# A change to a kernel

A Trainium2 kernel in Tile. Each change is traced through the code before it is run; then its result is given, and at the end why.

## The inputs

The reference program's inputs, by name, type and shape:

~~~text
x: float32 [1250, 512]
src: int32 [21250]
dst: int32 [21250]
edge_attr_64: float32 [21250, 64]
L0_gnn_Wq: float32 [512, 2048]
L0_gnn_bq: float32 [2048]
L0_gnn_Wk: float32 [512, 2048]
L0_gnn_bk: float32 [2048]
L0_gnn_Wv: float32 [512, 2048]
L0_gnn_bv: float32 [2048]
L0_gnn_Wskip: float32 [512, 2048]
L0_gnn_bskip: float32 [2048]
L0_gnn_Wlin: float32 [2048, 512]
L0_gnn_blin: float32 [512]
L0_gnn_gamma: float32 [512]
L0_gnn_beta: float32 [512]
L0_ffn_gate_w: float32 [4, 512]
L0_ffn_thr_w: float32 [1, 512]
L0_ffn_fc1_w: float32 [4, 512, 512]
L0_ffn_lora_A: float32 [4, 512, 16]
L0_ffn_lora_B: float32 [4, 16, 512]
L0_ffn_fc2_w: float32 [4, 512, 512]
L1_gnn_u: float32 [1, 16]
L1_gnn_W1: float32 [576, 1024]
L1_gnn_b1: float32 [1024]
L1_gnn_W2: float32 [1024, 512]
L1_gnn_b2: float32 [512]
L1_ffn_Wq: float32 [512, 512]
L1_ffn_bq: float32 [512]
L1_ffn_Wk: float32 [512, 512]
L1_ffn_bk: float32 [512]
L1_ffn_Wv: float32 [512, 512]
L1_ffn_bv: float32 [512]
L1_ffn_Wo: float32 [512, 512]
L1_ffn_bo: float32 [512]
L1_ffn_g1: float32 [512]
L1_ffn_beta1: float32 [512]
L1_ffn_g2: float32 [512]
L1_ffn_beta2: float32 [512]
L1_ffn_Wg: float32 [512, 8]
L1_ffn_bg: float32 [8]
L1_ffn_W1: float32 [8, 512, 256]
L1_ffn_b1: float32 [8, 256]
L1_ffn_W2: float32 [8, 256, 512]
L1_ffn_b2: float32 [8, 512]
~~~

## The kernel

This version passes the check below. Parts that the changes do not touch are left out, as marked.

~~~python
import math
from contextlib import ExitStack
import concourse.bass as bass
import concourse.tile as tile
from concourse import mybir
from concourse._compat import with_exitstack
from concourse.bass import ds
from concourse.masks import make_identity
F32 = mybir.dt.float32
F16 = mybir.dt.float16
I32 = mybir.dt.int32
AF = mybir.ActivationFunctionType
OP = mybir.AluOpType
AX = mybir.AxisListType
PSUM = bass.MemoryType.PSUM
DRAM = bass.MemoryType.DRAM
P = 128
N = 1250
D = 512
NB = 10
NP = NB * P
# ... lines 22 to 25 left out
WR = 16
NW = NP // WR
WC = 3
# ... lines 29 to 31 left out
NG = NW // 2
# ... lines 33 to 35 left out
BIG = 1e30
EPS = 1e-5
SA = 4.0
SW = 32.0
SP = 4096.0
# ... lines 41 to 46 left out
def body(ctx: ExitStack, tc: tile.TileContext, A, out, dbg=None):
# ... lines 48 to 51 left out
    dram = ctx.enter_context(tc.tile_pool(name="dram", bufs=1, space=DRAM))
    psum_es = ctx.enter_context(ExitStack())
    psum = psum_es.enter_context(tc.tile_pool(name="psum", bufs=2, space=PSUM))
    small = ctx.enter_context(tc.tile_pool(name="small", bufs=4))
    def bank(tag, name):
        return psum.tile([P, 512], F32, name=name, tag=tag, bufs=2)
    def split(hi, lo, src, scale):
        first = nc.scalar.activation(hi, src, AF.Copy, scale=float(scale))
        nc.vector.scalar_tensor_tensor(lo, src, float(scale), hi, op0=OP.mult, op1=OP.subtract)
        return first
# ... lines 62 to 68 left out
    def split_bias(hi, lo, src, bias):
        nc.scalar.activation(hi, src, AF.Identity, bias=bias)
        nc.vector.scalar_tensor_tensor(lo, src, bias, hi, op0=OP.add, op1=OP.subtract)
    def split_relu(hi, lo, src):
        nc.scalar.activation(hi, src, AF.Relu)
        nc.vector.scalar_tensor_tensor(lo, src, 0.0, hi, op0=OP.max, op1=OP.subtract)
    def mm3(ps, lh, ll, rh, rl, start, stop):
        nc.tensor.matmul(ps, lh, rh, start=start, stop=False)
        nc.tensor.matmul(ps, lh, rl, start=False, stop=False)
        nc.tensor.matmul(ps, ll, rh, start=False, stop=stop)
    minus_half = consts.tile([P, 1], F32)
    nc.vector.memset(minus_half, -0.5)
    def ln_stats(src, eps, tag, n=P):
        st = small.tile([P, 6], F32, name="st", tag=tag + "st")
        nc.vector.bn_stats(st[:n], src)
        mv = small.tile([P, 2], F32, name="mv", tag=tag + "mv")
        nc.vector.bn_aggr(mv[:n], st[:n])
        ve = small.tile([P, 1], F32, name="ve", tag=tag + "ve")
        nc.vector.tensor_scalar(ve[:n], mv[:n, 1:2], float(eps), None, op0=OP.add)
        rs = small.tile([P, 1], F32, name="rs", tag=tag + "rs")
        nc.gpsimd.tensor_tensor(rs[:n], ve[:n], minus_half[:n], op=OP.pow)
        return mv[:n, 0:1], rs[:n]
    def layernorm(dst, src, eps, tag, n=P):
        mu, rs = ln_stats(src, eps, tag, n)
        nc.vector.tensor_scalar(dst, src, mu, rs, op0=OP.subtract, op1=OP.mult)
    def norm_affine(dst, src, gamma, add, eps, tag, n=P, tmp=None):
        mu, rs = ln_stats(src, eps, tag, n)
        tmp = dst if tmp is None else tmp
        nc.vector.scalar_tensor_tensor(tmp, src, mu, gamma, op0=OP.subtract, op1=OP.mult)
        nc.vector.scalar_tensor_tensor(dst, tmp, rs, add, op0=OP.mult, op1=OP.add)
# ... lines 99 to 234 left out
    def fold(x, s, es):
# ... lines 236 to 239 left out
        tmp = wes.enter_context(tc.tile_pool(name="ftmp", bufs=1, side="right"))
        fes = wes.enter_context(ExitStack())
        one = fes.enter_context(tc.tile_pool(name="f1", bufs=1))
        two = fes.enter_context(tc.tile_pool(name="f2", bufs=2))
        man = wes.enter_context(ExitStack())
        man.enter_context(tc.manual_schedule())
        loaded, pieces = [], []
        live = Ctx()
        live.n = 0
# ... lines 249 to 258 left out
        def piece():
            assert not full()
            w, r, k, n, eye = loaded.pop(0)
            if w.t is None:
                w.t = spl.tile([P, 2, 4, D], F16, name="wspl", tag="spl")
                live.n += 1
            if eye:
                for q in range(n):
                    c = k + q
                    nc.vector.tensor_tensor(r[:, q, c * P:(c + 1) * P], r[:, q, c * P:(c + 1) * P], ident, op=OP.add)
            split(w.t[:, 0, k:k + n], w.t[:, 1, k:k + n], r[:, :n], SW)
            w.done = k + n
            ahead()
# ... lines 272 to 284 left out
        def columns():
# ... lines 286 to 291 left out
            bb = one.tile([P, 4, 4], F32, name="bb")
# ... lines 293 to 325 left out
        def norm_rows(b):
# ... lines 327 to 331 left out
            if b > 0:
                yr = two.tile([P, 2, D], F16, name="yr", bufs=3)
# ... lines 334 to 356 left out
        def alone(b):
# ... lines 358 to 362 left out
            nc.vector.scalar_tensor_tensor(ut, pr[:, :4], 1.0 / (SA * SW * math.sqrt(D)), x.cst, op0=OP.mult, op1=OP.add)
# ... lines 364 to 369 left out
        def rows(wl, h, brow):
            pb = bank("S", "pbr")
# ... lines 372 to 383 left out
        for k in range(4):
            for w, n in zip(qk[0], ("wqT", "wkT")):
                pieces.append((w, A[n], 0, k, 1, False))
# ... lines 387 to 396 left out
        next(ew)
# ... lines 398 to 401 left out
        def st():
            norm_stats(next(stats))
        def nr():
            norm_rows(next(norms))
        def ed():
            next(ew)
        def wi():
            next(wins)
# ... lines 410 to 413 left out
        for c, beside in enumerate(((st,), (ed, st), (columns,), (piece,))):
# ... lines 415 to 419 left out
        run(piece)
        for i in range(4):
            split(G[0][:, 0, i], G[0][:, 1, i], pgs[i], 1.0 / SW)
        vecs(*qk[0], 0)
        retire(*qk[0])
        beside = {1: ((piece, st), (piece, st), (piece, st), (piece, st), (st, st, st, norm_scales)),
                  2: ((wi, piece), (norm_shifts, piece, nr), (piece, nr, wi), (piece, nr), (nr, nr, ed)),
                  3: ((piece, nr), (piece, nr), (piece, nr), (piece, nr), (nr, nr, lora))}
        run(piece, piece, ed, wi, st)
# ... lines 429 to 453 left out
        split(cf[:, 0], cf[:, 1], pc[:64], 1.0 / SW)
# ... lines 455 to 460 left out
        nc.vector.tensor_scalar(brow, brow, SA * SW, None, op0=OP.mult)
        blocks = iter(range(NB))
        def more():
            if len(loaded) and not full():
                piece()
            b = next(blocks, None)
# ... lines 467 to 473 left out
        for q in range(4):
            s.tnext(q)
            piece()
        psk = [bank(t, "psk") for t in ("t", "t", "z", "z")]
        for h in range(4):
# ... lines 479 to 481 left out
            if h == 1:
                for g in range(2):
                    s.turn(g)
# ... lines 485 to 498 left out
        for i in range(4):
            split(x.sk[:, 0, i], x.sk[:, 1, i], psk[i], 1.0 / SW)
        split(x.brs[:, 0], x.brs[:, 1], brow, 1.0)
        wes.close()
    def counts(tmp, b, gsrc):
        cn = tmp.tile([P, 1], F32, name="cn")
        nc.vector.tensor_scalar(cn, gsrc[:, 2 * EA:], 1.0, None, op0=OP.max)
        nc.vector.reciprocal(cn, cn)
# ... lines 507 to 510 left out
        bb = slice(b * P, (b + 1) * P)
        nc.vector.tensor_tensor(gsrc[:, :EA], gsrc[:, :EA], gsrc[:, EA:2 * EA], op=OP.add)
        gh = tmp.tile([P, P], F16, name="gh")
        nc.scalar.activation(gh[:, :EA], gsrc[:, :EA], AF.Copy, scale=cn)
        nc.vector.scalar_tensor_tensor(gh[:, EA:], gsrc[:, :EA], cn, gh[:, :EA], op0=OP.mult, op1=OP.subtract)
        nc.sync.dma_start(ghd[bb, :], gh)
# ... lines 517 to 533 left out
    EPA = EPS * (SA * SW) ** 2
    def sparse(es, x):
# ... lines 536 to 539 left out
        U = one.tile([P, NG], F32, name="U")
# ... lines 541 to 545 left out
        TT = [one.tile([P, 2, 4, 8, WR, 4], F16, name="TT0")]
        xts = s.xts = [one.tile([P, 8, P], F16, name=f"xts{i}") for i in range(3)]
        XG = []
# ... lines 549 to 565 left out
        def load_u():
            uv = ud.rearrange("(g w d) h -> w (d h) g", w=2, d=WR)
            for w in range(2):
                nc.sync.dma_start(U[w * 64:w * 64 + 64], uv[w])
        def load_dst(b, slot=None):
# ... lines 571 to 579 left out
        def turn(g):
            nc.sync.dma_start_transpose(XT[g % 2].rearrange("p w c k e -> p (w c k) e"), XG[g % 4][:WP].rearrange("p w c n -> p (w c n)"))
        def tnext(q):
# ... lines 583 to 592 left out
            for m in range(4):
                h, j = divmod(4 * k + m, 4)
                src = ps[:, m * P:(m + 1) * P].rearrange("p (w d) -> p w d", d=WR)
                split_bias(t[:, 0, j, :, :, h], t[:, 1, j, :, :, h], src, TB[:, h, j:j + 1])
        def soft(g):
            t = TT[g // 4 % 2]
            ps = bank("S", "pS")
# ... lines 600 to 606 left out
            nc.vector.tensor_scalar(pe, DB[g % 2], rid[:, g:g + 1], -BIG, op0=OP.not_equal, op1=OP.mult)
            mx = small.tile([P, 1], F32, name="mx")
            nc.vector.tensor_tensor_reduce(pe, ps[:, :WE], pe, op0=OP.add, op1=OP.max, scale=1.0, scalar=-BIG, accum_out=mx)
            nm = small.tile([P, 1], F32, name="nm")
            nc.vector.tensor_scalar(nm, mx, -SC, 1e20, op0=OP.mult, op1=OP.min)
            eb = small.tile([P, 1], F32, name="eb")
            uu = U[:, g:g + 1]
            nc.vector.tensor_scalar(eb, nm, uu, uu, op0=OP.subtract, op1=OP.add)
            den = small.tile([P, 1], F32, name="den")
            nc.scalar.activation(pe, pe, AF.Exp, bias=eb, scale=SC, accum_out=den)
            rc = small.tile([P, 1], F32, name="rc")
            nc.vector.tensor_scalar(den, den, 1e-30, 1.0 / SP, op0=OP.max, op1=OP.mult)
            nc.vector.reciprocal(rc, den)
            p2 = ph
            pv = pe.rearrange("p (c e) -> p c e", c=WC)
            nc.scalar.activation(p2[:, 0, :, :WP], pv, AF.Copy, scale=rc)
            nc.vector.scalar_tensor_tensor(p2[:, 1, :, :WP], pv, rc, p2[:, 0, :, :WP], op0=OP.mult, op1=OP.subtract)
        def turn_p(g):
            nc.sync.dma_start_transpose(PTT[g % 2].rearrange("p a c n -> p (a c) n"), ph.rearrange("p a c n -> p (a c n)"))
        def loop():
            with ExitStack() as es:
                one = es.enter_context(tc.tile_pool(name="l1", bufs=1))
                two = es.enter_context(tc.tile_pool(name="l2", bufs=2))
                es.enter_context(tc.manual_schedule())
                XG.append(one.tile([P, 2, WC, 2 * D], F16, name="xg3"))
                TT.append(one.tile([P, 2, 4, 8, WR, 4], F16, name="TT1"))
# ... lines 633 to 635 left out
                def zgroup(g):
                    pt = PTT[g % 2]
                    ps = bank("z", "pz")
                    for c in range(WC):
                        for a, k in ((0, 0), (0, 1), (1, 0)):
                            for w in range(2):
                                ww = slice(w * 64, w * 64 + 64)
# ... lines 643 to 645 left out
                    split(ZR[g][:, 0], ZR[g][:, 1], ps, 1.0 / SP)
                def turn_z(g):
                    nc.sync.dma_start_transpose(ZT[g // 4 % 2][:, :, g % 4], ZR.pop(g).rearrange("p a n -> p (a n)"))
# ... lines 649 to 653 left out
                def outpart(b, h):
# ... lines 655 to 660 left out
                    if h == 3:
                        biases(ps, GT.pop(b), x.brs)
                        nc.gpsimd.tensor_tensor(FIN[b], FIN[b], bet, op=OP.add)
                def last(b):
                    ps, OUT[b] = PO.pop(b), FIN.pop(b)
                    norm_affine(OUT[b], ps, gam, OUT[b], EPA, "a", tmp=ps)
                def put(b):
                    nc.sync.dma_start(xad[b * P:(b + 1) * P, :], OUT.pop(b))
# ... lines 669 to 672 left out
                at = one.tile([P, AC, 2 * EA + 1], F16, name="at")
                nc.vector.memset(at[:, :, 2 * EA:], 1.0)
                WI, WA, RV, GT, OD = {}, {}, {}, {}, {}
                def attr_load(q):
# ... lines 677 to 680 left out
                    if k == 0:
                        RV[b] = nc.sync.value_load(x.sta[0:1, b:b + 1], min_val=0, max_val=E - w * P)
                        WI[b] = two.tile([P, AWIN[0]], I32, name="wi")
# ... lines 684 to 688 left out
                def attr_prep(q):
# ... lines 690 to 694 left out
                    if k == 0:
                        wf = two.tile([P, AWIN[0]], F32, name="wf")
                        nc.vector.tensor_scalar(wf[:, :w], WI[b][:, :w], float(-b * P), None, op0=OP.add)
                        WI[b] = wf
                    split(at[:, :n, :EA], at[:, :n, EA:2 * EA], WA[q][:, :n], SA)
# ... lines 700 to 702 left out
                def attrs(q):
# ... lines 704 to 707 left out
                    pg = bank("z", "pG")
                    for c in range(n):
                        nc.tensor.matmul(pg[:, :2 * EA + 1], OD[q][:, c], at[:, c], start=c == 0, stop=c == n - 1)
                    if k == 0:
                        GT[b] = one.tile([P, 2 * EA + 1], F32, name="gt")
                        nc.vector.tensor_copy(GT[b], pg[:, :2 * EA + 1])
                    else:
                        nc.vector.tensor_tensor(GT[b], GT[b], pg[:, :2 * EA + 1], op=OP.add)
# ... lines 716 to 721 left out
                for g in range(4 * NB + 6):
# ... lines 723 to 729 left out
                    if g + 2 < NG:
                        turn(g + 2)
# ... lines 732 to 742 left out
                    if k == 1 and 0 < b <= NB:
                        GT[b - 1] = turn_sel(two, GT[b - 1])
# ... lines 745 to 757 left out
        s.turn, s.tnext, s.soft, s.turn_p, s.loop = turn, tnext, soft, turn_p, loop
        return s
    def dense(x):
        with ExitStack() as es:
# ... lines 762 to 771 left out
            for b in range(NB):
# ... lines 773 to 775 left out
                def chunk(e0, k):
# ... lines 777 to 784 left out
                    split(at[:k, :EA], at[:k, EA:2 * EA], ca[:k], SA)
# ... lines 786 to 792 left out
                    for o, n in NSL:
                        ps = bank("S", "pF")
# ... lines 795 to 805 left out
                nc.vector.tensor_scalar(z, acc[:, :N], 0.0, -BIG, op0=OP.is_equal, op1=OP.mult)
                nc.scalar.activation(lt, acc[:, :N], AF.Ln, bias=tiny)
                nc.vector.scalar_tensor_tensor(lt, lt, 1.0 / SC, z, op0=OP.mult, op1=OP.add)
                nc.sync.dma_start(Ls[b * P:(b + 1) * P], lt)
                nc.sync.dma_start(Gs[b * P:(b + 1) * P], acc[:, N:])
        with ExitStack() as es:
            one = es.enter_context(tc.tile_pool(name="q1", bufs=1))
            two = es.enter_context(tc.tile_pool(name="q2", bufs=2))
            U = one.tile([P, NB, 4], F32, name="qU")
            nc.sync.dma_start(U, ud.rearrange("(b p) h -> p b h", p=P))
# ... lines 816 to 823 left out
            for h in range(4):
                for b in range(NB):
                    bb = slice(b * P, (b + 1) * P)
                    t = two.tile([P, 2, 4, P], F16, name="qT")
                    for j in range(4):
                        ps = bank("t", "qpT")
                        for c in range(4):
                            mm3(ps[:, :P], x.G[h][:, 0, c, j * P:(j + 1) * P], x.G[h][:, 1, c, j * P:(j + 1) * P],
                                xh[:, c, bb], xl[:, c, bb], c == 0, c == 3)
                        split_bias(t[:, 0, j], t[:, 1, j], ps[:, :P], x.TB[:, h, j:j + 1])
                    L = one.tile([P, N], F32, name="qL")
                    nc.sync.dma_start(L, Ls[bb])
                    m3 = small.tile([P, 3], F32, name="m3")
                    for k, (n0, n) in enumerate(NSL):
                        ps = bank("S", "qpS")
                        for j in range(4):
                            mm3(ps[:, :n], t[:, 0, j], t[:, 1, j], xh[:, j, n0:n0 + n], xl[:, j, n0:n0 + n], j == 0, j == 3)
                        nc.vector.tensor_tensor_reduce(L[:, n0:n0 + n], ps[:, :n], L[:, n0:n0 + n], op0=OP.add, op1=OP.max,
                                                       scale=1.0, scalar=-BIG, accum_out=m3[:, k:k + 1])
# ... lines 843 to 845 left out
                    nc.vector.tensor_scalar(nm, mx, -SC, 1e20, op0=OP.mult, op1=OP.min)
                    eb = small.tile([P, 1], F32, name="eb")
                    uu = U[:, b, h:h + 1]
                    nc.vector.tensor_scalar(eb, nm, uu, uu, op0=OP.subtract, op1=OP.add)
                    den = small.tile([P, 1], F32, name="den")
                    nc.scalar.activation(L, L, AF.Exp, bias=eb, scale=SC, accum_out=den)
                    rc = small.tile([P, 1], F32, name="rc")
                    nc.vector.tensor_scalar(den, den, 1e-30, 1.0 / SP, op0=OP.max, op1=OP.mult)
                    nc.vector.reciprocal(rc, den)
                    nc.scalar.activation(ph[:, 0, :N], L, AF.Copy, scale=rc)
                    nc.vector.scalar_tensor_tensor(ph[:, 1, :N], L, rc, ph[:, 0, :N], op0=OP.mult, op1=OP.subtract)
# ... lines 857 to 860 left out
                    for i in range(4):
                        xc = two.tile([P, NB, 2, P], F16, name="qxc")
# ... lines 863 to 868 left out
                        split(zt[:, 0, i], zt[:, 1, i], ps[:, :P], 1.0 / SP)
                    ps = bank("fo", "qpo")
                    for i in range(4):
                        if h == 0:
                            mm3(ps, xh[:, i, bb], xl[:, i, bb], x.sk[:, 0, i], x.sk[:, 1, i], i == 0, False)
                        mm3(ps, zt[:, 0, i], zt[:, 1, i], x.W[h][:, 0, i], x.W[h][:, 1, i], h > 0 and i == 0, i == 3 and h < 3)
                    acc = two.tile([P, D], F32, name="qacc")
                    if h > 0:
                        nc.sync.dma_start(acc, skd[bb, :])
                    if h == 3:
                        gt = two.tile([P, 2 * EA + 1], F32, name="qgt")
                        nc.sync.dma_start(gt, Gs[bb])
                        biases(ps, turn_sel(two, counts(two, b, gt)), x.brs)
                    if h == 0:
                        nc.scalar.activation(acc, ps, AF.Copy)
                    else:
                        nc.vector.tensor_tensor(acc, acc, ps, op=OP.add)
                    if h < 3:
                        nc.sync.dma_start(skd[bb, :], acc)
                    else:
                        xi = load_x(two, b, "qx")
                        nc.vector.tensor_tensor(xi, xi, bet, op=OP.add)
                        norm_affine(acc, acc, gam, xi, EPA, "a")
                        nc.sync.dma_start(xad[bb, :], acc)
# ... lines 893 to 896 left out
    late = ctx.enter_context(tc.tile_pool(name="late", bufs=1, side="right"))
# ... lines 898 to 900 left out
    yT = late.tile([P, 2, 4, NP], F16)
# ... lines 902 to 917 left out
    x4d = dram.tile([NP, D], F32, name="x4d")
    xcd = dram.tile([NP, D], F32, name="xcd")
    yd = dram.tile([NP, D], F32, name="yd")
    ymd = dram.tile([MT * P, D], F32, name="ymd")
    def load_w(pool, raws, name, src, nk, width, scale=SW, t=None, tag="rw"):
# ... lines 923 to 925 left out
        for k0 in range(0, nk, step):
# ... lines 927 to 930 left out
            if width > 512:
                for n0 in range(0, width, 512):
                    split(t[:, 0, k0, n0:n0 + 512], t[:, 1, k0, n0:n0 + 512], rr[:, 0, n0:n0 + 512], scale)
            else:
                w = 512 // width
                for k in range(k0, k1, w):
                    split(t[:, 0, k:k + w], t[:, 1, k:k + w], rr[:, k - k0:k - k0 + w], scale)
# ... lines 938 to 946 left out
    def rows2(pool, o, src, scale):
        q, n = o.shape[1], o.shape[2]
        r = pool.tile([q, n], F32, name="r2f", tag=f"r2f{q}_{n}")
        nc.sync.dma_start(r, src.rearrange("(q n) -> q n", n=n) if len(src.shape) == 1 else src)
        t = pool.tile([q, 2, n], F16, name="r2h", tag=f"r2h{q}_{n}")
        split(t[:, 0], t[:, 1], r, scale)
        for k in range(2):
            nc.sync.dma_start(o[k:k + 1], t[:, k])
    def norm_T(b, pool):
        y = pool.tile([P, D], F32, name="yn")
        layernorm(y, xs[:, b], EPS, "n")
        yr = pool.tile([P, 2, D], F16, name="yr")
        split(yr[:, 0], yr[:, 1], y, SA)
        nc.sync.dma_start_transpose(yT[:, :, :, b * P:(b + 1) * P].rearrange("p a k n -> p (a k) n"), yr.rearrange("p a n -> p (a n)"))
        return y
    def stage_b(es, raws, f1):
        one = es.enter_context(tc.tile_pool(name="b1", bufs=1))
        two = es.enter_context(tc.tile_pool(name="b2", bufs=2))
        sm = es.enter_context(tc.tile_pool(name="bsm", bufs=4))
# ... lines 966 to 968 left out
        split(gws[:, 0], gws[:, 1], gw, SW)
# ... lines 970 to 972 left out
        for e in range(4):
            split(las[:, e, :, 0], las[:, e, :, 1], la[:, e], SW)
        cf = one.tile([P, 2, D], F16, name="cf")
        nc.sync.dma_start(cf, cfd)
        norm_T(0, two)
        norm_T(1, two)
        for e in range(4):
            load_w(one, raws, "f1", A["fc1T"][e], 4, D, t=f1[e])
        def gate(b):
            bb = slice(b * P, (b + 1) * P)
            pg = bank("S", "pgt")
            for k in range(4):
                mm3(pg[:, :5], yT[:, 0, k, bb], yT[:, 1, k, bb], gws[:, 0, k], gws[:, 1, k], k == 0, k == 3)
            isc = 1.0 / (SA * SW)
            lg = sm.tile([P, 8], F32, name="lg")
            nc.vector.tensor_scalar(lg[:, :5], pg[:, :5], isc, None, op0=OP.mult)
            mx = sm.tile([P, 1], F32, name="gmx")
            nc.vector.tensor_reduce(mx, lg[:, :4], axis=AX.X, op=OP.max)
            nc.vector.tensor_scalar(lg[:, :4], lg[:, :4], mx, None, op0=OP.subtract)
            nc.vector.tensor_scalar(lg[:, 4:5], lg[:, 4:5], -1.0, 80.0, op0=OP.mult, op1=OP.min)
            ex = sm.tile([P, 8], F32, name="gex")
            nc.scalar.activation(ex[:, :5], lg[:, :5], AF.Exp)
            rr = sm.tile([P, 2], F32, name="grr")
            nc.vector.tensor_reduce(rr[:, 0:1], ex[:, :4], axis=AX.X, op=OP.add)
            nc.vector.tensor_scalar(rr[:, 1:2], ex[:, 4:5], 1.0, 4.0, op0=OP.add, op1=OP.mult)
            nc.vector.reciprocal(rr, rr)
            w = sm.tile([P, 4], F32, name="gw4")
            nc.vector.tensor_scalar(w, ex[:, :4], rr[:, 0:1], rr[:, 1:2], op0=OP.mult, op1=OP.subtract)
            nc.vector.tensor_scalar(w, w, 0.0, None, op0=OP.max)
            ws = sm.tile([P, 2], F32, name="gws2")
            nc.vector.tensor_reduce(ws[:, 0:1], w, axis=AX.X, op=OP.add)
            nc.vector.tensor_scalar(ws[:, 1:2], ws[:, 0:1], 0.0, None, op0=OP.is_equal)
            nc.vector.tensor_tensor(ws[:, 0:1], ws[:, 0:1], ws[:, 1:2], op=OP.add)
            nc.vector.reciprocal(ws[:, 0:1], ws[:, 0:1])
            nc.vector.tensor_scalar(w, w, ws[:, 0:1], 1.0 / (SA * SW * SW), op0=OP.mult, op1=OP.mult)
            return w
        for s in range(5):
            n0 = s * 256
            w2 = [gate(2 * s), gate(2 * s + 1)]
            for b in (2 * s + 2, 2 * s + 3):
                if b < NB:
                    norm_T(b, two)
            pls = [bank("z", "pl") for _ in range(2)]
            for e in range(4):
                hd = two.tile([P, 2, 4, 256], F16, name="hd")
                for m2 in range(2):
                    ps = bank("t", "ph")
                    for q in range(2):
                        m = 2 * m2 + q
                        for k in range(4):
                            mm3(ps[:, q * 256:(q + 1) * 256], f1[e][:, 0, k, m * P:(m + 1) * P], f1[e][:, 1, k, m * P:(m + 1) * P],
                                yT[:, 0, k, n0:n0 + 256], yT[:, 1, k, n0:n0 + 256], k == 0, k == 3)
                    split_relu(hd[:, 0, 2 * m2:2 * m2 + 2], hd[:, 1, 2 * m2:2 * m2 + 2], ps.rearrange("p (q n) -> p q n", q=2))
                for o in range(2):
                    oo = slice(o * P, (o + 1) * P)
# ... lines 1028 to 1033 left out
            for o in range(2):
                b = 2 * s + o
                pl = pls[o][:, :P].rearrange("p (e a r) -> p e a r", e=4, a=2)
                l1 = sm.tile([P, 4, 2, 16], F32, name="l1")
                nc.scalar.activation(l1, pl, AF.Copy)
                l2 = sm.tile([P, 4, 16], F32, name="l2")
                nc.vector.tensor_tensor(l2, l1[:, :, 0], l1[:, :, 1], op=OP.add)
                nc.vector.tensor_tensor(l2, l2, w2[o][:, :, None].to_broadcast([P, 4, 16]), op=OP.mult)
                l2f = l2.rearrange("p e r -> p (e r)")
                lh = sm.tile([P, P], F16, name="lh")
                split(lh[:, :64], lh[:, 64:], l2f, SA)
                pt = psum.tile([P, P], F16, name="ptl", tag="S")
                nc.tensor.transpose(pt, lh, ident)
                lT = sm.tile([P, P], F16, name="lT")
# ... lines 1048 to 1051 left out
                nc.vector.scalar_tensor_tensor(xs[:, b], po, 1.0 / (SA * SW), xs[:, b], op0=OP.mult, op1=OP.add)
    def stage_c(es, raws, b2):
        one = es.enter_context(tc.tile_pool(name="c1", bufs=1, side="right"))
        two = es.enter_context(tc.tile_pool(name="c2", bufs=2, side="right"))
# ... lines 1056 to 1067 left out
        nc.scalar.activation(wa, wr, AF.Copy, scale=SW)
        nc.vector.scalar_tensor_tensor(wbf[:EA], wr[:EA], SW, wa[:EA], op0=OP.mult, op1=OP.subtract)
        rows2(one, wb[EA:EA + 2], A["L1_gnn_b1"], SA * SW)
        w2 = load_w(one, raws, "w2", A["L1_gnn_W2"], 8, D)
        yield
        def prep(b):
            if b < NB:
                y = norm_T(b, two)
# ... lines 1076 to 1079 left out
        for s in range(5):
            n0 = s * 256
            prep(2 * s + 2)
            prep(2 * s + 3)
            h = two.tile([P, 2, 8, 256], F16, name="hc")
            for m2 in range(4):
                ps = bank("t", "phc")
                for q in range(2):
                    m = 2 * m2 + q
                    mm = slice(m * P, (m + 1) * P)
                    pq = ps[:, q * 256:(q + 1) * 256]
                    for k in range(4):
                        mm3(pq, w1[:, 0, k, mm], w1[:, 1, k, mm],
                            yT[:, 0, k, n0:n0 + 256], yT[:, 1, k, n0:n0 + 256], k == 0, False)
                    nc.tensor.matmul(pq, wa[:, mm], aggT[:, n0:n0 + 256], start=False, stop=False)
                    nc.tensor.matmul(pq, wb[:, m], agg2[:, n0:n0 + 256], start=False, stop=True)
                split_relu(h[:, 0, 2 * m2:2 * m2 + 2], h[:, 1, 2 * m2:2 * m2 + 2], ps.rearrange("p (q n) -> p q n", q=2))
            for o in range(2):
                b = 2 * s + o
                oo = slice(o * P, (o + 1) * P)
# ... lines 1100 to 1102 left out
                nc.vector.scalar_tensor_tensor(xs[:, b], po, 1.0 / (SA * SW * SW), xs[:, b], op0=OP.mult, op1=OP.add)
                nc.sync.dma_start(xcd[b * P:(b + 1) * P, :], xs[:, b])
                nc.sync.dma_start(yd[b * P:(b + 1) * P, :], norm_T(b, two))
    def attn_weights(pool, raws, ctxT):
        wv = load_w(None, raws, "Wv", A["L1_ffn_Wv"], 4, D, t=ctxT[:, :, :, :D])
        wqk = []
        for n in ("Wq", "Wk"):
            wqk.append(load_w(pool, raws, n, A["L1_ffn_" + n], 4, D))
        bv = pool.tile([2, 1, D], F16, name="bv")
        rows2(pool, bv, A["L1_ffn_bv"], SA * SW)
        rows2(pool, bo, A["L1_ffn_bo"], SA * SW)
        return wqk, wv, bv
    def attention(dl, weights, bqk, vhl, ctxT):
        wqk, wv, bv = weights
        with ExitStack() as es:
            qk = es.enter_context(tc.tile_pool(name="atqk", bufs=2, side="right"))
            big = es.enter_context(tc.tile_pool(name="atbig", bufs=5, side="right"))
            at = es.enter_context(tc.tile_pool(name="at1", bufs=1, side="right"))
            sm = es.enter_context(tc.tile_pool(name="dsm", bufs=4, side="right"))
            ps3 = es.enter_context(tc.tile_pool(name="psd", bufs=2, space=PSUM))
            es.enter_context(tc.manual_schedule())
            ph = [at.tile([P, 2, NP], F16, name=f"dph{i}") for i in range(4)]
            for t in ph:
                nc.gpsimd.memset(t[:, :, N:], 0.0)
            PTD = [[at.tile([P, 2, NB, 256], F16, name=f"ptd{e}{i}") for i in range(2)] for e in range(2)]
            KS = ((0, 512), (512, 512), (1024, N - 1024))
            HV = [slice(0, 64), slice(64, P)]
            scale = 0.125 / (SA * SW) ** 2
            units = [(hp, b) for hp in range(4) for b in range(NB)]
            NU = len(units)
            QN, KN, QS, KH, ST, PJ = {}, {}, {}, {}, {}, {}
            LG, PE, MN, DEN, RC, AV = {}, {}, {}, {}, {}, {}
            def piece(hp, v, s):
                if s == 0:
                    if v == 0:
                        QN[hp] = qk.tile([P, NP], F16, name="qn")
                        QS[hp] = qk.tile([P, 2, NP], F16, name="qs")
                        ST[hp, v] = qk.tile([P, NP], F16, name="ql", bufs=1)
                    else:
                        KN[hp] = qk.tile([P, NP], F16, name="kn")
                        KH[hp] = qk.tile([P, 2, NP], F16, name="kh2")
                        ST[hp, v] = qk.tile([P, NP], F16, name="kh", bufs=1)
                nn = slice(s * 256, s * 256 + 256)
                mm = slice(hp * P, (hp + 1) * P)
# ... lines 1147 to 1157 stand in the diff
                        for k in range(2):
                            if v == 0:
                                nc.sync.dma_start(QS[hp][HV[k], e], (QN[hp], st)[k][HV[e]])
                            else:
                                nc.sync.dma_start(KH[hp][HV[k], e], st[HV[e]])
            def value(b):
                bb = slice(b * P, (b + 1) * P)
                ps = AV[b] = ps3.tile([P, D], F32, name="pv", tag="m")
                for k in range(4):
                    mm3(ps, yT[:, 0, k, bb], yT[:, 1, k, bb], wv[:, 0, k], wv[:, 1, k], k == 0, False)
                nc.tensor.matmul(ps, ones2, bv[:, 0], start=False, stop=True)
            def value_split(b):
                split(vhl[:, b, :, 0], vhl[:, b, :, 1], AV.pop(b).rearrange("p (h d) -> p h d", h=8), 1.0 / SW)
            def logits(t, e):
                if t >= NU:
                    return
                hp, b = units[t]
                bb = slice(b * P, (b + 1) * P)
                ps = LG[t, e] = ps3.tile([P, 3 * D], F32, name="pS", tag="S")
                for n0, n in KS:
                    nc.tensor.matmul(ps[:, n0:n0 + n], QS[hp][:, e, bb], KH[hp][:, e, n0:n0 + n], start=True, stop=False)
                if e == 1:
                    for n0, n in KS:
                        for i in range(2):
                            nc.tensor.matmul(LG[t, i][:, n0:n0 + n], QN[hp][HV[i], bb], KN[hp][HV[i], n0:n0 + n], start=False, stop=True)
            def evac(t, e):
                if t >= NU:
                    return
                if e == 0:
                    MN[t] = sm.tile([P, 2], F32, name="dmn")
                pe = PE[t, e] = big.tile([P, N], F32, name="pe", tag="pe")
                nc.vector.tensor_scalar(pe, LG.pop((t, e))[:, :N], -scale, None, op0=OP.mult, op1=OP.min, accum_out=MN[t][:, e:e + 1])
            def expo(t, e):
                if t >= NU:
                    return
                if e == 0:
# ... lines 1194 to 1205 stand in the diff
                pe, p2 = PE[t, e], ph[t % 2 * 2 + e]
                nc.scalar.activation(p2[:, 0, :N] if direct(t, e) else pe, pe, AF.Copy, scale=RC[t][:, e:e + 1])
            def low(t, e):
                pe, p2 = PE.pop((t, e)), ph[t % 2 * 2 + e]
                if direct(t, e):
                    nc.vector.scalar_tensor_tensor(p2[:, 1, :N], pe, RC[t][:, e:e + 1], p2[:, 0, :N], op0=OP.mult, op1=OP.subtract)
                else:
                    nc.vector.tensor_copy(p2[:, 0, :N], pe)
                    nc.gpsimd.tensor_tensor(p2[:, 1, :N], pe, p2[:, 0, :N], op=OP.subtract)
            def turn(t, e):
                if t < 0:
                    return
                o = t % 2
                nc.sync.dma_start_transpose(PTD[e][t // 2 % 2][:, :, :, o * P:(o + 1) * P].rearrange("p a c n -> p (a c) n"),
                                            ph[t % 2 * 2 + e].rearrange("p a n -> p (a n)"))
            def av(p, half):
                if half == 0:
                    AV[p] = ps3.tile([P, D], F32, name="pav", tag="m")
                ps, hp = AV[p], p // 5
                for c in range(5 * half, 5 * half + 5):
                    n = rows_of(c)
                    for a, k in ((0, 0), (0, 1), (1, 0)):
# ... lines 1228 to 1246 stand in the diff
            vals = iter(range(4, NB))
            for e in range(2):
                logits(0, e)
            for e in range(2):
# ... lines 1251 to 1323 stand in the diff
        sm = es.enter_context(tc.tile_pool(name="aosm", bufs=4))
        wo = one.tile([P, 2, 4, D], F16, name="wo")
        for k in range(2):
# ... lines 1327 to 1351 stand in the diff
            nc.vector.scalar_tensor_tensor(lg, pg[:, :8], 1.0 / (SA * SW), bg, op0=OP.mult, op1=OP.add)
            m8 = sm.tile([P, 8], F32, name="m8")
            nc.vector.max(m8, lg)
            i8 = sm.tile([P, 8], mybir.dt.uint32, name="i8")
            nc.vector.max_index(i8, m8, lg)
# ... lines 1357 to 1363 stand in the diff
            w1 = wp.tile([P, 8, 2, 4, 256], F16, name="mw1")
            w2 = wp.tile([P, 8, 2, 2, D], F16, name="mw2")
            for e in range(8):
                nc.scalar.dma_start(w1[:, e].rearrange("p a k n -> p (a k n)"), m1d[e])
            for e in range(8):
                nc.scalar.dma_start(w2[:, e].rearrange("p a k n -> p (a k n)"), m2d[e])
            mo = es.enter_context(tc.tile_pool(name="mo1", bufs=1, reuse_waits="tile"))
            two = es.enter_context(tc.tile_pool(name="mo2", bufs=2, reuse_waits="tile"))
            pm = es.enter_context(tc.tile_pool(name="psm", bufs=2, space=PSUM))
            ones = mo.tile([P, P], F16, name="ones")
            nc.vector.memset(ones, 1.0)
            lower = mo.tile([P, P], F16, name="lower")
            nc.vector.memset(lower, -1.0)
            nc.gpsimd.affine_select(out=lower, in_=lower, pattern=[[-1, P]], compare_op=OP.is_ge, fill=0.0,
                                    base=0, channel_multiplier=1)
            ioi = mo.tile([P, 2, P], I32, name="ioi")
            nc.gpsimd.iota(ioi[:, 0], pattern=[[1, P]], base=0, channel_multiplier=0)
            nc.gpsimd.iota(ioi[:, 1], pattern=[[P, P]], base=0, channel_multiplier=1)
            io = mo.tile([P, P], F16, name="io")
            nc.vector.tensor_copy(io, ioi[:, 0])
            tof = mo.tile([P, MT], F32, name="tof")
            nc.vector.tensor_scalar(tof, ioi[:, 0, :MT], float(P), None, op0=OP.mult)
            tok = mo.tile([P, NB], F16, name="tok")
            nc.vector.memset(tok, 0.0)
            for b in range(NB):
                n = rows_of(b)
                nc.vector.tensor_copy(tok[:n, b:b + 1], ioi[:n, 1, b:b + 1])
            pR = pm.tile([P, D], F32, name="pR", tag="y")
            for b in range(NB):
                nc.tensor.matmul(pR[:, 8 * b:8 * NB + 8].rearrange("p (b e) -> p b e", e=8), ones,
# ... lines 1394 to 1404 left out
            nc.vector.tensor_scalar(off, sc[:, 3, 7:], float(P), None, op0=OP.mult)
            sm8 = mo.tile([P, NB, 8], F32, name="sm8")
            nc.vector.tensor_tensor(sm8, pR[:, :8 * NB].rearrange("p (b e) -> p b e", e=8), off[:, None, :8].to_broadcast([P, NB, 8]), op=OP.add)
            nc.vector.tensor_tensor(sm8, sm8, OH, op=OP.mult)
# ... lines 1409 to 1411 left out
            nc.vector.tensor_tensor(srel, slf[:, None, :].to_broadcast([P, MT, NB]), tof[:, :, None].to_broadcast([P, MT, NB]), op=OP.subtract)
            slot = mo.tile([P, NB], I32, name="slot")
# ... lines 1414 to 1423 left out
            rows2(mo, b2r, A["L1_ffn_b2"], SA * SW)
# ... lines 1425 to 1429 left out
            def fetch(t):
                pk = pm.tile([P, D], F32, name="pk", tag="k")
                oh = two.tile([P, NB, P], F16, name="oh")
# ... lines 1433 to 1435 left out
                ix = two.tile([P, 1], I32, name="ix", bufs=4)
                nc.vector.tensor_copy(ix, pk[:, 0:1])
                xg = two.tile([P, 2 * D], F16, name="xmg", bufs=3)
                nc.gpsimd.indirect_dma_start(out=xg, out_offset=None, in_=x4r[:, :],
                                             in_offset=bass.IndirectOffsetOnAxis(ap=ix, axis=0))
                XT[t] = two.tile([P, 8, P], F16, name="xmt", bufs=3)
                nc.sync.dma_start_transpose(XT[t], xg)
                ev = nc.vector.value_load(ei[0:1, t:t + 1], min_val=0, max_val=7)
                wt = two.tile([P, 2, 2048], F16, name="wmt")
# ... lines 1445 to 1447 left out
            def tile_(t):
# ... lines 1449 to 1454 left out
                hf = two.tile([P, 2, P], F32, name="hf")
                hh = two.tile([P, 2, 2, P], F16, name="hh")
                for m in range(2):
                    for k in range(4):
                        mm = slice(m * P, (m + 1) * P)
                        mm3(ps[:, m * P:(m + 1) * P], v1[:, 0, k, mm], v1[:, 1, k, mm], xt[:, k], xt[:, 4 + k], k == 0, k == 3)
                    nc.scalar.activation(hf[:, m], ps[:, m * P:(m + 1) * P], AF.Gelu, bias=b1[:, ds(ea, 1), m], scale=1.0 / (SA * SW))
                split(hh[:, 0], hh[:, 1], hf, SA)
# ... lines 1463 to 1466 left out
                y = two.tile([P, D], F32, name="ym")
                nc.scalar.activation(y, py, AF.Copy, scale=1.0 / (SA * SW))
# ... lines 1469 to 1477 left out
            nc.scalar.dma_start(x4, x4d.rearrange("(b p) n -> p b n", p=P))
            for b in range(NB):
                n = rows_of(b)
                yg = two.tile([P, D], F32, name="yg", bufs=4)
                nc.gpsimd.indirect_dma_start(out=yg[:n], out_offset=None, in_=ymd[:, :],
                                             in_offset=bass.IndirectOffsetOnAxis(ap=slot[:n, b:b + 1], axis=0))
                t = two.tile([P, D], F32, name="mt", bufs=4)
                nc.gpsimd.tensor_tensor(t[:n], yg[:n], x4[:n, b], op=OP.add)
                norm_affine(t[:n], t[:n], g2[:n], xs[:n, b], EPS, "n", n)
# ... lines 1487 to 1492 left out
    def advance(gen):
        next(gen, None)
# ... lines 1495 to 1500 left out
    split(wgs[:, 0], wgs[:, 1], wg, SW)
# ... lines 1502 to 1505 left out
    bqk = late.tile([P, 2, 4], F32)
    nc.sync.dma_start(bqk, A["bqkcols"])
    nc.scalar.activation(bqk, bqk, AF.Copy, scale=SA * SW)
# ... lines 1509 to 1524 left out
    vp = vs.enter_context(tc.tile_pool(name="dvhl", bufs=1))
    vhl = vp.tile([P, NB, 8, 2, 64], F16, name="vhl")
    ctxT = vp.tile([P, 2, 4, NP], F16, name="ctxT")
    dl = ExitStack()
    weights = attn_weights(dl.enter_context(tc.tile_pool(name="dwqk", bufs=1)), raws, ctxT)
# ... lines 1530 to 1539 left out
    attention(dl, weights, bqk, vhl, ctxT)
    vs.close()
    if "x4" in dbg:
        for b in range(NB):
            nc.sync.dma_start(dbg["x4"][b * P:(b + 1) * P], x4d[b * P:(b + 1) * P, :])
# ... lines 1545 to 1582 left out
~~~

## The check

Each version is built for the chip and then run in the instruction-level simulator with its race detector on. The run must end, and the outputs must be finite and agree with the reference within bounds. A version can fail by a data race, a semaphore race, a deadlock, NaN or inf, wrong values, a read of memory that it has not written, or a refusal by the build. The simulator fills memory that was never written with NaN and refuses most reads of bytes that still belong to an earlier tile. Tile gives a tile its slot at its first write; tiles of one tag take their slots in the order in which the code first writes them, while other ready work may be reordered; a deadlock over slots is found when the kernel is built. The race detector takes semaphore waits and drains, with what follows from them, as order. Queue order serves between TensorE's matmuls and transposes, except in the row-tile case below; on another engine it does not order a compute instruction's write after an earlier compute instruction's read, whatever the distance. It also counts as data races, when nothing orders them, two engines on one PSUM bank and 32-partition quadrant, reads included; two matmuls from different row tiles of one tiling mode into one bank and quadrant; and two Pool instructions in which different Q7 cores both read or both write the same 16 partitions, the cores being counted from each operand's start partition. A wait on an engine's compute instruction covers its earlier compute instructions. Most reads of SBUF or PSUM bytes last written under another tensor's name are refused, padding included.

## Change 1, to the kernel above

~~~diff
--- before.py
+++ after.py
@@ -1147,11 +1147,14 @@
                 ps = PJ[hp, v, s] = ps3.tile([P, D], F32, name="pq", tag="m")
                 for k in range(4):
                     mm3(ps[:, :256], wqk[v][:, 0, k, mm], wqk[v][:, 1, k, mm], yT[:, 0, k, nn], yT[:, 1, k, nn], k == 0, k == 3)
-            def piece_split(hp, v, s):
+            def piece_hi(hp, v, s):
                 nn = slice(s * 256, s * 256 + 256)
-                ps = PJ.pop((hp, v, s))
+                hi = QN[hp] if v == 0 else ST[hp, v]
+                nc.scalar.activation(hi[:, nn], PJ[hp, v, s][:, :256], AF.Identity, bias=bqk[:, v, hp:hp + 1])
+            def piece_lo(hp, v, s):
+                nn = slice(s * 256, s * 256 + 256)
                 hi, lo = (QN[hp], ST[hp, v]) if v == 0 else (ST[hp, v], KN[hp])
-                split_bias(hi[:, nn], lo[:, nn], ps[:, :256], bqk[:, v, hp:hp + 1])
+                nc.vector.scalar_tensor_tensor(lo[:, nn], PJ.pop((hp, v, s))[:, :256], bqk[:, v, hp:hp + 1], hi[:, nn], op0=OP.add, op1=OP.subtract)
                 if s == 4:
                     st = ST.pop((hp, v))
                     for e in range(2):
@@ -1194,12 +1197,14 @@
                     DEN[t] = sm.tile([P, 2], F32, name="dden")
                 pe = PE[t, e]
                 nc.scalar.activation(pe, pe, AF.Exp, bias=MN[t][:, e:e + 1], scale=-1.0, accum_out=DEN[t][:, e:e + 1])
-            def recip(t):
+            def recip(t, e):
                 if t >= NU:
                     return
-                RC[t] = sm.tile([P, 2], F32, name="drc")
-                nc.vector.tensor_scalar(DEN[t], DEN[t], 1.0 / SP, None, op0=OP.mult)
-                nc.vector.reciprocal(RC[t], DEN[t])
+                if e == 0:
+                    RC[t] = sm.tile([P, 2], F32, name="drc")
+                d, r = DEN[t][:, e:e + 1], RC[t][:, e:e + 1]
+                nc.vector.tensor_scalar(d, d, 1.0 / SP, None, op0=OP.mult)
+                nc.vector.reciprocal(r, d)
             def direct(t, e):
                 return t >= NU - 1 or (e == 0 and t % 2 == 0)
             def norm(t, e):
@@ -1228,19 +1233,23 @@
                         for e in range(2):
                             nc.tensor.matmul(ps[HV[e], :256], vhl[:n, c, 2 * hp + e, a], PTD[e][p % 2][:n, k, c],
                                              start=c == 0 and a == 0 and k == 0, stop=c == NB - 1 and a == 1)
-            def av_split(p):
+            def av_hi(p):
                 hp, n0 = p // 5, p % 5 * 256
-                split(ctxT[:, 0, hp, n0:n0 + 256], ctxT[:, 1, hp, n0:n0 + 256], AV.pop(p)[:, :256], 1.0 / SP)
-            for s in range(4):
-                for v in range(2):
-                    piece(0, v, s)
-                    piece_split(0, v, s)
+                nc.scalar.activation(ctxT[:, 0, hp, n0:n0 + 256], AV[p][:, :256], AF.Copy, scale=1.0 / SP)
+            def av_lo(p):
+                hp, n0 = p // 5, p % 5 * 256
+                nc.vector.scalar_tensor_tensor(ctxT[:, 1, hp, n0:n0 + 256], AV.pop(p)[:, :256], 1.0 / SP, ctxT[:, 0, hp, n0:n0 + 256],
+                                               op0=OP.mult, op1=OP.subtract)
+            def pieces_now(*qs):
+                for q in qs:
+                    piece(*q)
+                    piece_hi(*q)
+                    piece_lo(*q)
+            pieces_now(*[(0, v, s) for s in range(4) for v in range(2)])
             for b in range(2):
                 value(b)
                 value_split(b)
-            for v in range(2):
-                piece(0, v, 4)
-                piece_split(0, v, 4)
+            pieces_now(*[(0, v, 4) for v in range(2)])
             for b in range(2, 4):
                 value(b)
                 value_split(b)
@@ -1251,73 +1260,92 @@
                 evac(0, e)
                 expo(0, e)
                 logits(1, e)
-            recip(0)
+            for e in range(2):
+                recip(0, e)
             todo = iter([(hp, v, s) for hp in range(1, 4) for v in range(2) for s in range(5)])
             count = {3: 2, 4: 3, 5: 2, 6: 3}
             for u in (9, 19):
                 count.update({u: 1, u + 1: 1, u + 2: 1, u + 3: 2, u + 4: 1, u + 5: 2, u + 6: 1, u + 7: 1})
-            late_split = []
+            his, los = [], []
+            def split_hi():
+                while his:
+                    f, g, q = his.pop(0)
+                    f(*q)
+                    los.append((g, q))
+            def split_lo():
+                while los:
+                    g, q = los.pop(0)
+                    g(*q)
             fin = None
-            fins = []
-            def pieces():
-                n = count.get(t, 0)
-                if n:
-                    count[t] = n - 1
-                    if len(late_split) == 1:
-                        splits()
-                    q = next(todo)
-                    piece(*q)
-                    late_split.append(q)
-            def splits():
-                while late_split:
-                    piece_split(*late_split.pop(0))
+            plan = {}
+            for b in range(8):
+                t0 = 35 + b
+                for k, dt in (("mm", 0), ("u", 1), ("y", 2), ("gate", 4)):
+                    plan.setdefault(t0 + dt, []).append((k, b))
             for t in range(NU + 4):
                 odd = t % 2
                 p1, p2 = (t - 3) // 2, (t - 4) // 2
                 if t == 28:
-                    splits()
+                    split_hi()
+                    split_lo()
                     dl.close()
-                    fin, gate = attn_out(es, ctxT, ps3)
+                    fin = attn_out(es, ctxT, ps3)
                 if not odd and 0 <= p2 < 20:
                     av(p2, 1)
-                if odd:
-                    pieces()
+                    his.append((av_hi, av_lo, (p2,)))
                 if t < NU:
                     norm(t, 0)
                 evac(t + 1, 0)
                 expo(t + 1, 0)
+                split_lo()
                 logits(t + 2, 0)
+                if odd and count.get(t, 0):
+                    q = next(todo)
+                    piece(*q)
+                    his.append((piece_hi, piece_lo, q))
+                    count[t] -= 1
                 if t < NU:
                     norm(t, 1)
                 evac(t + 1, 1)
-                splits()
-                if not odd and 0 <= p2 < 20:
-                    av_split(p2)
-                    if p2 >= 15:
-                        fins += [2 * (p2 - 15), 2 * (p2 - 15) + 1]
+                recip(t + 1, 0)
                 expo(t + 1, 1)
+                split_hi()
                 logits(t + 2, 1)
-                turn(t - 1, 1) if t <= NU else None
+                if t <= NU:
+                    turn(t - 1, 1)
                 for e in range(2):
                     if t < NU:
                         low(t, e)
-                recip(t + 1)
+                recip(t + 1, 1)
                 if t < NU:
                     turn(t, 0)
+                for k, b in plan.get(t, ()):
+                    fin[k](b)
                 if odd and 0 <= p1 < 20:
                     av(p1, 0)
-                while count.get(t, 0):
-                    pieces()
+                for _ in range(count.get(t, 0)):
+                    if t < 7 or _:
+                        split_hi()
+                        split_lo()
+                    q = next(todo)
+                    piece(*q)
+                    his.append((piece_hi, piece_lo, q))
                 if t < 3:
                     for b in (next(vals), next(vals)):
                         value(b)
                         value_split(b)
-                if fins and t >= 35:
-                    fin(fins.pop(0))
-            for b in fins:
-                fin(b)
-            for b in range(NB):
-                gate(b)
+            split_hi()
+            split_lo()
+            for b in (8, 9):
+                fin["mm"](b)
+            for b in (8, 9):
+                fin["u"](b)
+            for t in range(NU + 4, NU + 8):
+                for k, b in plan.get(t, ()):
+                    fin[k](b)
+            for k in ("y", "gate"):
+                for b in (8, 9):
+                    fin[k](b)
     def attn_out(es, ctxT, ps3):
         two = es.enter_context(tc.tile_pool(name="ao2", bufs=2))
         one = es.enter_context(tc.tile_pool(name="ao1", bufs=1))
@@ -1327,25 +1355,33 @@
             nc.scalar.dma_start(wo[:, :, 2 * k:2 * k + 2].rearrange("p a k n -> p a (k n)"), wod[:, k])
         g1 = row_bcast(one, "g1", A["L1_ffn_g1"], D)
         be1 = row_bcast(one, "be1", A["L1_ffn_beta1"], D)
-        def fin(b):
+        U, PW = {}, {}
+        def fin_mm(b):
             bb = slice(b * P, (b + 1) * P)
-            u = two.tile([P, D], F32, name="u")
-            nc.sync.dma_start(u, yd[bb, :])
-            ps = ps3.tile([P, D], F32, name="pwo", tag="m")
+            U[b] = two.tile([P, D], F32, name="u", bufs=3)
+            nc.sync.dma_start(U[b], yd[bb, :])
+            ps = PW[b] = ps3.tile([P, D], F32, name="pwo", tag="m")
             for k in range(4):
                 mm3(ps, ctxT[:, 0, k, bb], ctxT[:, 1, k, bb], wo[:, 0, k], wo[:, 1, k], k == 0, False)
             nc.tensor.matmul(ps, ones2, bo[:, 0], start=False, stop=True)
-            nc.vector.scalar_tensor_tensor(u, ps, 1.0 / (SA * SW), u, op0=OP.mult, op1=OP.add)
-            norm_affine(u, u, g1, be1, EPS, "n")
-            nc.sync.dma_start(x4d[bb, :], u)
+        def fin_u(b):
+            u = U[b]
+            nc.vector.scalar_tensor_tensor(u, PW.pop(b), 1.0 / (SA * SW), u, op0=OP.mult, op1=OP.add)
+            U[b] = u, ln_stats(u, EPS, "n")
+        def fin_y(b):
+            bb = slice(b * P, (b + 1) * P)
+            u, (mu, rs) = U.pop(b)
+            nc.vector.scalar_tensor_tensor(u, u, mu, g1, op0=OP.subtract, op1=OP.mult)
+            nc.vector.scalar_tensor_tensor(u, u, rs, be1, op0=OP.mult, op1=OP.add)
             yr = two.tile([P, 2, D], F16, name="yr")
             split(yr[:, 0], yr[:, 1], u, SA)
+            nc.sync.dma_start_transpose(yT[:, :, :, bb].rearrange("p a k n -> p (a k) n"), yr.rearrange("p a n -> p (a n)"))
             nc.sync.dma_start(x4r[bb, :], yr.rearrange("p a n -> p (a n)"))
-            nc.sync.dma_start_transpose(yT[:, :, :, bb].rearrange("p a k n -> p (a k) n"), yr.rearrange("p a n -> p (a n)"))
+            nc.sync.dma_start(x4d[bb, :], u)
         def gate(b):
             bb = slice(b * P, (b + 1) * P)
             n = rows_of(b)
-            pg = ps3.tile([P, D], F32, name="pgl", tag="m")
+            pg = ps3.tile([P, 3 * D], F32, name="pgl", tag="S")
             for k in range(4):
                 mm3(pg[:, :8], yT[:, 0, k, bb], yT[:, 1, k, bb], wgs[:, 0, k], wgs[:, 1, k], k == 0, k == 3)
             lg = sm.tile([P, 8], F32, name="mlg")
@@ -1357,7 +1393,7 @@
             i8f = sm.tile([P, 1], F32, name="i8f")
             nc.vector.tensor_copy(i8f, i8[:, 0:1])
             nc.vector.tensor_scalar(OH[:n, b], io8[:n], i8f[:n], None, op0=OP.is_equal)
-        return fin, gate
+        return {"mm": fin_mm, "u": fin_u, "y": fin_y, "gate": gate}
     def moe():
         with ExitStack() as es:
             wp = es.enter_context(tc.tile_pool(name="mow", bufs=1, side="right", reuse_waits="tile"))
~~~

### Trace

1. Hunks in order.
 - `piece_split` becomes `piece_hi` (ACT, reads PSUM tag "m") and `piece_lo` (DVE, pops PJ, then the s == 4 DMAs).
 - `recip(t)` becomes `recip(t, e)`, on columns of DEN and RC.
 - `av_split` becomes `av_hi`/`av_lo`, and the prologue uses `pieces_now`.
 - The main loop gets the queues `his` and `los`, and `plan` schedules mm/u/y/gate.
 - `fin` becomes three functions: `u` gets bufs=3, and the DMAs at the end are reordered.
 - `gate` takes its PSUM from tag "S" ([P, 3*D]) instead of "m".

2. PSUM space. Tag "S" has 2 slots of 3 banks and "m" has 2 of 1 bank: 8 banks, as before. The gate tile has exactly the shape of "S". At t = 39, the first gate, `logits(t + 2, ..)` returns because 41 ≥ 40. Both LG tiles of unit 39 were read by `evac` at t = 38. The "S" slots are therefore free.

3. First trips, prologue and t = 0..2. `pieces_now` runs piece, hi, lo in turn, so one "m" tile is live at a time. `value`/`value_split` do the same. `recip(0, e)` comes after both `expo(0, e)`.

4. The reciprocal. At trip t, `recip(t + 1, 0)` follows `expo(t + 1, 0)`, which writes DEN column 0. `recip(t + 1, 1)` follows `expo(t + 1, 1)`, which writes column 1. `RC[t]` is made at e == 0, and both columns are written before `norm(t + 1, ..)` of the next trip. The arithmetic is unchanged per column, and every column is written before it is read.

5. "m" slots at t = 3..4, with pieces named A, B, ... At t = 3, A is written and its hi done. `av(0, 0)` takes the second slot. The tail loop has t < 7, so `split_lo` reads A out, and B takes that slot. At t = 4, `av(0, 1)` is queued and `split_hi` does B and AV0. The tail reads both out before C, splits C before D and D before E. E stays in `his`. At most two are live.

6. t = 5. `split_lo` finds `los` empty. F is written, so E and F hold both slots. `split_hi` moves both to `los`. Then `av(1, 0)` first-writes a third "m" tile, while `split_lo` for E and F stands later in the text, in the tail loop. Is this a slot cycle? PE waits at AV1 for `piece_lo(E)` on DVE. DVE before it has `low(5, ..)`, `recip(6, 1)` and `evac(6, 1)`. These need `norm(5, ..)`, `expo(6, ..)` and `logits(6, ..)`, and the last was issued on PE at t = 4. `piece_hi(E)` stands earlier on ACT. Nothing DVE needs stands behind AV1 on PE, so the wait is finite when each engine keeps its own order. It would be a deadlock only if `manual_schedule` also forbade DVE to advance past a blocked PE instruction in program order.

7. t = 9..12. K is written at t = 9, with `av(3, 0)` beside it: two. At t = 10 K's lo is done and L joins AV3: two. At t = 11 AV3 is read out and M is written. L and M are live when `av(4, 0)` asks for a slot, and no `split_lo` follows in this trip. It comes at t = 12, after `evac(13, 0)`. That evac needs `logits(13, 0)`, issued at t = 11 ahead of AV4 on PE. On ACT, `norm(12, 0)` and `expo(13, 0)` need no later matmul. On PE, `logits(14, 0)` stands after AV4, and the pending lo does not need it. Again PE stalls, with no cycle between engines. The same shape recurs with t = 13 and with 21, 23.

8. Does DVE or ACT wait on sync, and sync on the stalled PE? `low(11, ..)` writes ph[2] and ph[3], read by the turns of unit 9, issued at t = 9 and 10. `turn(9, ..)` overwrites PTD slot 0, last read by `av(2, 1)` at t = 8. `turn(10, 0)` writes slot 1, last read by `av(3, 1)` at t = 10, before AV4. No return path to AV4 arises.

9. Are Q and K complete before their logits? J, the last piece of hp 1, is written at t = 6. Its hi is at t = 7 and its lo and DMAs at t = 8. `split_lo` stands before `logits(10, 0)` in that trip. For hp 2 the last piece is at t = 16, hi 17, lo 18, ahead of `logits(20, 0)`. For hp 3 it is t = 26, hi 27, lo 28 at the forced split, ahead of `dl.close()` and `logits(30, 0)`. The counts sum to 10 + 10 + 10 = 30, which is the length of `todo`.

10. Output tail. `av(15, 1)` is at t = 34, hi at 34, lo at 35 before `fin["mm"](0)`. mm(2) at 37 follows lo of p = 16 at 37. mm(4) at 39 follows p = 17, and mm(6) at 41 follows p = 18. lo of p = 19 is at 43, ahead of mm(8) and mm(9). So no block of ctxT is read early. On "m": PW0 and AV16 at 35; at 36 u(0) frees PW0 before mm(1); at 37 lo frees AV16 and u(1) frees PW1, then mm(2) and `av(17, 0)`. Two live throughout. After the loop PW8 and PW9 are two.

11. `u` slots. In one trip the list runs y(b-2), u(b-1), mm(b), so at most three u tiles are live. At the end 7, 8, 9 are live, and y(6) ran at 43. The small tiles with tags "nmv" and "nrs" (bufs 4) hold for b = 7, 8, 9: three. The one extra u slot is 2 KiB per partition. The total of the pools cannot be formed from the printed lines.

12. PSUM conflicts and order. `piece_lo` and `av_lo` read the output of their hi, so ACT and DVE never read the bank together. That order is needed, since the Trainium skill's page on PSUM says that reads by two engines on one bank and quadrant collide. `fin_y` writes yT, whose piece and value readers end by t = 26. gate(b) follows y(b) by two trips, or by program order at the end, and reads the transposed block through tracked deps. All transposes stay on the sync queue, the one stream in use here. Swapping the x4r, yT and x4d DMAs changes no address.

13. Legality. hi outputs are fp16 in SBUF. lo has one PSUM tensor input and one SBUF input, with an SBUF scalar, as the old split did. `ln_stats` now reads u in SBUF, as before. All new names are defined before use.

14. Weighing. The riskiest point is the third "m" tile of steps 6 and 7. It closes by `split_lo()` standing on DVE behind nothing that needs the waiting `av(p1, 0)`. It remains open how strictly the builder orders engines against each other under `manual_schedule`, on which the Trainium skill does not say. No race, unwritten read or wrong value was found. The forecast is a pass, with a slot deadlock as the main alternative.

Verdict before the run: it passes the check (chance of passing: 60 in 100).

### Result

The version passed the check.

## Why change 1 passed

A near version deadlocked:

~~~text
DeadlockException: Deadlock detected!
Tile pgl_29369 (needed by I-29370, InstMatmult from kernel.py::76) is waiting for a slot of tag 'm' of pool 'psd' (bufs=2); all of that tag's slots are held by pav_29306, pwo_29292.
If the tiles on a line above must be live at the same time, raise bufs= for their tag or give some of them another tag.
  line 1610, in kernel: with _tile.TileContext(nc) as tc:
~~~

From that version to this one:

~~~diff
--- before.py
+++ after.py
@@ -1339,5 +1339,10 @@
             for b in (8, 9):
                 fin["mm"](b)
-            for k in ("u", "y", "gate"):
+            for b in (8, 9):
+                fin["u"](b)
+            for t in range(NU + 4, NU + 8):
+                for k, b in plan.get(t, ()):
+                    fin[k](b)
+            for k in ("y", "gate"):
                 for b in (8, 9):
                     fin[k](b)
@@ -1354,5 +1359,5 @@
         def fin_mm(b):
             bb = slice(b * P, (b + 1) * P)
-            U[b] = two.tile([P, D], F32, name="u")
+            U[b] = two.tile([P, D], F32, name="u", bufs=3)
             nc.sync.dma_start(U[b], yd[bb, :])
             ps = PW[b] = ps3.tile([P, D], F32, name="pwo", tag="m")
@@ -1377,5 +1382,5 @@
             bb = slice(b * P, (b + 1) * P)
             n = rows_of(b)
-            pg = ps3.tile([P, D], F32, name="pgl", tag="m")
+            pg = ps3.tile([P, 3 * D], F32, name="pgl", tag="S")
             for k in range(4):
                 mm3(pg[:, :8], yT[:, 0, k, bb], yT[:, 1, k, bb], wgs[:, 0, k], wgs[:, 1, k], k == 0, k == 3)
~~~

The easiest place to break is PSUM tag "m", with two slots. `plan` lists each trip as gate, y, u, mm. At t = 40 that is `gate(1)`, `fin_y(3)`, `fin_u(4)`, `fin_mm(5)`. Two "m" tiles are then held: `pwo` of block 4, written at t = 39, and `pav` of p = 18, begun at t = 39. `fin_u(4)` frees the first, but stands after `gate(1)`. `av_lo(18)` frees the second, at t = 41. A gate tile on "m" would be a third, and the gate's own DVE reads precede both frees, so the wait closes on itself.

The near version's message shows this: `pgl` waits for tag 'm', held by a `pav` and a `pwo`. It names no block; `gate(1)` is likely, since at t = 39 `split_lo()` has already freed AV17 before `gate(0)`. Here `name="pgl", tag="S"` puts the gate on slots idle since `evac` of unit 39 at t = 38.

A third "m" tile at `av(1, 0)` is harmless: its own readers come in later trips, behind the `piece_lo` that frees a slot. The deciding rule is the slot rule: under `manual_schedule`, the instruction that frees the slot a tile waits for must not stand behind the waiting tile's own readers on the same engine. It comes from the message and the code's order. That `manual_schedule` keeps that order is inferred.

On a chip. No chip run of this version is shown, and a pass in the simulator leaves that open.

The trace in hindsight. Steps 2 and 10 decided it: gates on idle "S" slots, at most two "m" tiles in the tail. The trace ranked `av(p1, 0)` as riskiest and did not ask what the gate would have done on "m"; its closure in steps 6 and 7 stands.

Step 7, "recurs with t = 13 and with 21, 23", omits 15 and 25, where two pieces are also unread at `av(p1, 0)`.
Step 11, "at most three u tiles", is a true bound but a loose one: within a trip `fin_y` precedes `fin_mm`, so the peak is two. Three (7, 8, 9) arise only after the loop.
Step 13, "with an SBUF scalar": true of `piece_lo`; `av_lo` takes the immediate `1.0 / SP`.

The pass settles the doubt left in step 14: the builder accepts the stalled `av`. It also settles the space total step 11 could not form.

To carry over. When evacuations of a two-slot PSUM tag are deferred in a manually scheduled loop, count the live tiles at each new first write, and check that the instruction freeing a slot does not stand behind the waiting tile's own readers on the same engine.
